# A change to a kernel

A Trainium2 kernel in raw Bass. Each change is traced through the code before it is run; then its result is given, and at the end why.

## The inputs

The reference program's inputs, by name, type and shape:

~~~text
x: float32 [32, 56, 128]
ctx_768: float32 [32, 1500, 96]
g_xattn: float32 [4]
g_ffn: float32 [4]
L0_xattn_Wq: float32 [128, 128]
L0_xattn_bq: float32 [128]
L0_xattn_Wk: float32 [96, 128]
L0_xattn_bk: float32 [128]
L0_xattn_Wv: float32 [96, 128]
L0_xattn_bv: float32 [128]
L0_xattn_Wo: float32 [128, 128]
L0_xattn_bo: float32 [128]
L0_xattn_ln_gamma: float32 [128]
L0_xattn_ln_beta: float32 [128]
L0_ffn_gate_w: float32 [128, 64]
L0_ffn_gate_b: float32 [64]
L0_ffn_w1: float32 [64, 128, 512]
L0_ffn_b1: float32 [64, 512]
L0_ffn_w2: float32 [64, 512, 128]
L0_ffn_b2: float32 [64, 128]
L1_xattn_Wq: float32 [128, 1024]
L1_xattn_Wk: float32 [96, 1024]
L1_xattn_Wv: float32 [96, 1024]
L1_xattn_Wo: float32 [1024, 128]
L1_xattn_bo: float32 [128]
L1_ffn_router_w: float32 [128, 16]
L1_ffn_wg_r: float32 [16, 128, 32]
L1_ffn_wu_r: float32 [16, 128, 32]
L1_ffn_wd_r: float32 [16, 32, 128]
L1_ffn_wg_s: float32 [2, 128, 64]
L1_ffn_wu_s: float32 [2, 128, 64]
L1_ffn_wd_s: float32 [2, 64, 128]
L2_xattn_W_d2v: float32 [128, 96]
L2_xattn_b_d2v: float32 [128]
L2_xattn_W_img: float32 [128, 128]
L2_xattn_b_img: float32 [128]
L2_xattn_W_txt: float32 [128, 128]
L2_xattn_b_txt: float32 [128]
L2_xattn_W_att0: float32 [64, 128]
L2_xattn_b_att0: float32 [64]
L2_xattn_W_att1: float32 [64, 128]
L2_xattn_b_att1: float32 [64]
L2_xattn_W_f1: float32 [512, 256]
L2_xattn_b_f1: float32 [512]
L2_xattn_W_f2: float32 [128, 512]
L2_xattn_b_f2: float32 [128]
L2_ffn_gate_w: float32 [128, 8]
L2_ffn_sw_gate: float32 [128, 128]
L2_ffn_sw_up: float32 [128, 128]
L2_ffn_sw_down: float32 [128, 128]
L2_ffn_ew_gate: float32 [8, 128, 128]
L2_ffn_ew_up: float32 [8, 128, 128]
L2_ffn_ew_down: float32 [8, 128, 128]
L3_xattn_Wq: float32 [128, 128]
L3_xattn_bq: float32 [128]
L3_xattn_Wk: float32 [96, 128]
L3_xattn_bk: float32 [128]
L3_xattn_Wv: float32 [96, 128]
L3_xattn_bv: float32 [128]
L3_xattn_Wo: float32 [128, 128]
L3_xattn_bo: float32 [128]
L3_ffn_w1: float32 [512, 128]
L3_ffn_b1: float32 [512]
L3_ffn_w2: float32 [128, 512]
L3_ffn_b2: float32 [128]
~~~

## The kernel

This version passes the check below. Parts that the changes do not touch are left out, as marked.

~~~python
from contextlib import ExitStack
import numpy as np
import concourse.bass as bass
from concourse import mybir
F32 = mybir.dt.float32
F32R = mybir.dt.float32r
BF16 = mybir.dt.bfloat16
I16 = mybir.dt.int16
I32 = mybir.dt.int32
U32 = mybir.dt.uint32
ALU = mybir.AluOpType
ACT = mybir.ActivationFunctionType
AX = mybir.AxisListType
B, NQ, D = 32, 56, 128
NK, DC = 1500, 96
T = B * NQ
CH = 448
NCH = T // CH
TT = 112
NT = T // TT
# ... lines 21 to 25 left out
KT, KP = 12, 125
# ... lines 27 to 33 left out
        self.sem = nc.alloc_semaphore(name)
        self.base = 0
    def at(self, n):
        return self.base + n
class Core:
    def __init__(self, nc, ctx, d, out):
        self.nc, self.ctx, self.d, self.out = nc, ctx, d, out
        self.ps = ctx.enter_context(nc.psum_tensor("ps", [128, 8, 512], F32))
        self.xT = self.sb("xT", [D, T])
        self.xn = self.sb("xn", [D, T])
        self.OT = self.sb("OT", [D, T])
        self.J = self.sb("J", [128, 128])
        self.ones = self.sb("ones", [128, 128])
        self.ident = self.sb("ident", [128, 128])
        self.sum_row = self.sb("sum_row", [128, 2, 128])
        self.vec = self.sb("vec", [128, NVEC])
        self.tg = self.sb("tg", [128, 8])
        self.eps = self.sb("eps", [128, 1])
        self.signals, self.part = [], 0
        self.new_signals()
    def sb(self, name, shape, dt=F32, ctx=None):
        return (ctx or self.ctx).enter_context(self.nc.sbuf_tensor(name, shape, dt))
    def sig(self, name):
        s = Signal(self.nc, f"{name}_{self.part}")
        self.signals.append(s)
        return s
    def new_signals(self):
        nc, old = self.nc, self.signals
        if old:
            with nc.Block() as block:
                @block.gpsimd
                def _(pool):
                    nc.clear_and_free_semaphores([s.sem for s in old])
        self.signals = []
        self.part += 1
        self.step = {e: self.sig(f"{e}_step") for e in ("dve", "act", "pe", "pool")}
        self.queries_made, self.queries_act, self.queries_dve = (
            self.sig(f"queries_{n}") for n in ("made", "act", "dve"))
        self.attend = {n: self.sig(f"attend_{n}") for n in ATTEND_ALL}
        self.mean_ready = self.sig("mean_ready")
        self.centred = self.sig("centred")
# ... lines 75 to 80 stand in the diff
            ins.then_inc(s.sem, 1)
            s.base += 1
            eng.wait_ge(s.sem, s.base)
        return link
VECS = ["L0_bq", "L0_bo", "L0_g", "L0_b", "L1_bo", "L3_bo", "L3_b2",
        "d2v", "img", "txt", "att0", "att1", "f2"] + [f"f1_{c}" for c in range(4)] \
    + [f"ffb1_{c}" for c in range(4)]
NVEC = len(VECS)
def v(core, name, p=128):
    n = VECS.index(name)
    return core.vec[0:p, n:n + 1]
def start_up(core):
    nc, d = core.nc, core.d
    loaded, g_in = core.sig("loaded"), core.sb("g_in", [128, 8])
    consts, zeroed = core.sig("consts"), core.sig("zeroed")
    with nc.Block() as block:
        @block.sync
        def _(sp):
            sp.dma_start(core.xT[:, :], d["xT"]).then_inc(loaded.sem, 16)
            sp.dma_start(core.vec[:, :], d["vec"]).then_inc(loaded.sem, 16)
            sp.dma_start(g_in[:, :], d["gates"]).then_inc(loaded.sem, 16)
            sp.wait_ge(loaded.sem, 48)
        @block.scalar
        def _(act):
            act.wait_ge(loaded.sem, 48)
            nc.scalar.activation(core.tg[:, :], g_in[:, :], ACT.Tanh).then_inc(consts.sem, 1)
        @block.vector
        def _(dve):
            nc.vector.memset(core.J[:, :], 1.0 / D).then_inc(consts.sem, 1)
            nc.vector.memset(core.ones[:, :], 1.0).then_inc(consts.sem, 1)
            nc.vector.memset(core.eps[:, :], LN_EPS).then_inc(consts.sem, 1)
        @block.gpsimd
        def _(pool):
            nc.gpsimd.memset(core.ident[:, :], 0.0).then_inc(zeroed.sem, 1)
            pool.wait_ge(zeroed.sem, 1)
            nc.gpsimd.affine_select(out=core.ident[:, :], in_=core.ident[:, :], compare_op=ALU.not_equal,
                                    fill=1.0, base=0, pattern=[[-1, 128]],
                                    channel_multiplier=1).then_inc(consts.sem, 1)
            nc.gpsimd.memset(core.sum_row[:, :, :], 0.0).then_inc(zeroed.sem, 1)
            pool.wait_ge(zeroed.sem, 2)
            for j in range(2):
                nc.gpsimd.affine_select(out=core.sum_row[:, j, :].rearrange("p (g c) -> p g c", c=32),
                                        in_=core.sum_row[:, j, :].rearrange("p (g c) -> p g c", c=32),
                                        compare_op=ALU.not_equal, fill=1.0, base=-((DH + 1) * j + DH),
# ... lines 125 to 174 stand in the diff
    with nc.Block() as block:
        @block.vector
        def _(dve):
            link = core.linker(dve, "dve")
            link(nc.vector.scalar_tensor_tensor(out=core.xT[:, :], in0=src[:, :],
                                                scalar=core.tg[:, gate:gate + 1], in1=core.xT[:, :],
                                                op0=ALU.mult, op1=ALU.add))
def context_statistics(core, rk, amax, csum):
    nc, d = core.nc, core.d
    with ExitStack() as ctx:
        ct = core.sb("cs_ct", [KA, 2, NK], F32, ctx)
        wk = core.sb("cs_wk", [KA, D], F32, ctx)
        sq = core.sb("cs_sq", [KP, 2, KT, D], F32, ctx)
        junk = core.sb("cs_junk", [KA, NK], F32, ctx)
        am = core.sb("cs_am", [DC, B], F32, ctx)
        n2 = core.sb("cs_n2", [KP, B * KT], F32, ctx)
        w_in, normed = core.sig("cs_w_in"), core.sig("cs_normed")
        ct_in = [core.sig(f"cs_ct_in{s}") for s in range(2)]
        projected, squared, reduced, maxed, summed, ones_row = (core.sig(f"cs_{n}") for n in (
            "projected", "squared", "reduced", "maxed", "summed", "ones_row"))
        with nc.Block() as block:
            @block.sync
            def _(sp):
                sp.dma_start(wk[:, :], d["L0_WkA"]).then_inc(w_in.sem, 16)
                with sp.Fori(0, B // 2) as i:
                    for s in range(2):
                        sp.wait_ge(projected.sem, 2 * i + s + 1)
                        sp.wait_ge(maxed.sem, 2 * i + s + 1)
# ... lines 203 to 209 left out
            def _(pe):
# ... lines 211 to 213 left out
                with pe.Fori(0, B // 2) as i:
                    for s in range(2):
                        pe.wait_ge(ct_in[s].sem, 16 * i + 16)
                        pe.wait_ge(squared.sem, 2 * i + s + 1)
# ... lines 218 to 223 left out
            def _(act):
                act.sem_inc(squared.sem, 2)
                act.sem_inc(summed.sem, 2)
                act.wait_ge(ones_row.sem, 1)
                with act.Fori(0, B // 2) as i:
                    for s in range(2):
# ... lines 230 to 235 left out
                        nc.scalar.activation(sq[:, s, :, :].rearrange("p j n -> p (j n)"),
                                             core.ps[0:KP, 3 * s:3 * s + 3, :].rearrange("p b n -> p (b n)"),
                                             ACT.Square).then_inc(squared.sem, 1)
                act.wait_ge(reduced.sem, B + 2)
                nc.scalar.activation(rk[:, :], n2[:, :], ACT.Sqrt).then_inc(normed.sem, 1)
            @block.vector
            def _(dve):
                link = core.linker(dve, "dve")
                dve.sem_inc(reduced.sem, 2)
                dve.sem_inc(maxed.sem, 2)
                with dve.Fori(0, B // 2) as i:
                    for s in range(2):
# ... lines 248 to 250 left out
                        dve.wait_ge(squared.sem, 2 * i + s + 3)
                        nc.vector.tensor_reduce(n2[:, bass.ds((2 * i + s) * KT, KT)], sq[:, s, :, :],
# ... lines 253 to 257 left out
                link(nc.vector.reciprocal(rk[:, :], n2[:, :]))
                link(nc.vector.tensor_scalar(rk[:, :], rk[:, :], float(8) ** -0.5, None, ALU.mult))
def l2_norm_queries(core, qp, qn):
    nc, d = core.nc, core.d
    w_in = core.sig("l2q_w_in")
    mm1, qpd, sqd, mm2, nrm = (core.sig(f"l2q_{n}") for n in ("mm", "qp", "sq", "sum", "norm"))
    with ExitStack() as ctx:
        wq = core.sb("l2q_w", [D, D], F32, ctx)
        x2 = core.sb("l2q_x2", [D, T], F32, ctx)
        with nc.Block() as block:
# ... lines 268 to 271 left out
            def _(pe):
                pe.wait_ge(w_in.sem, 16)
                for c in range(NCH):
                    nc.tensor.matmul(core.ps[:, c, 0:CH], wq[:, :], core.xn[:, c * CH:(c + 1) * CH],
                                     start=True, stop=True).then_inc(mm1.sem, 1)
                for c in range(NCH):
                    pe.wait_ge(sqd.sem, c + 1)
                    nc.tensor.matmul(core.ps[:, 4 + c, 0:CH], core.ones[:, :], x2[:, c * CH:(c + 1) * CH],
                                     start=True, stop=True).then_inc(mm2.sem, 1)
            @block.scalar
            def _(act):
                for c in range(NCH):
                    s = slice(c * CH, (c + 1) * CH)
                    act.wait_ge(qpd.sem, c + 1)
                    nc.scalar.activation(x2[:, s], qp[:, s], ACT.Square).then_inc(sqd.sem, 1)
                act.wait_ge(sqd.sem, NCH)
                for c in range(NCH):
                    act.wait_ge(mm2.sem, c + 1)
                    nc.scalar.activation(x2[:, c * CH:(c + 1) * CH], core.ps[:, 4 + c, 0:CH],
                                         ACT.Sqrt).then_inc(nrm.sem, 1)
            @block.vector
            def _(dve):
                link = core.linker(dve, "dve")
                for c in range(NCH):
# ... lines 296 to 298 left out
                dve.wait_ge(qpd.sem, NCH)
                for c in range(NCH):
                    s = slice(c * CH, (c + 1) * CH)
                    dve.wait_ge(nrm.sem, c + 1)
                    link(nc.vector.tensor_scalar(x2[:, s], x2[:, s], 1e-12, None, ALU.max))
                    link(nc.vector.reciprocal(x2[:, s], x2[:, s]))
                    link(nc.vector.tensor_tensor(qn[:, s], qp[:, s], x2[:, s], ALU.mult))
HB = B // 2
NP = HB // 2
def attention(core, L, src, bo, scale=1.0, keep_max=True, clip=None, rk=None, dh=8, csum=None):
# ... lines 309 to 320 left out
    with outer:
        fold_weights(core, L, M, N, cq, scale, keep_max, dh, values)
        if few:
            with nc.Block() as block:
                @block.gpsimd
                def _(pool):
                    link = core.linker(pool, "pool")
# ... lines 328 to 331 left out
        for half in range(2):
            with ExitStack() as ctx:
                qp = core.sb(f"{L}_qp{half}", [KM if keep_max else KA, HB, HQ], F32, ctx)
                make_queries(core, qp, M, cq, src, scale, half)
# ... lines 336 to 339 left out
def fold_weights(core, L, M, N, cq, scale, keep_max, dh, values):
    nc, d, ps = core.nc, core.d, core.ps
    with ExitStack() as c2:
        w_in, m_mm, m_sb = (core.sig(f"{L}_{n}") for n in ("w_in", "fold_mm", "fold_sb"))
# ... lines 344 to 358 left out
        with nc.Block() as block:
            @block.sync
            def _(sp):
                for dst, name in loads:
                    sp.dma_start(dst, d[f"{L}_{name}"]).then_inc(w_in.sem, 16)
# ... lines 364 to 397 left out
def make_queries(core, qp, M, cq, src, scale, half):
    nc, ps = core.nc, core.ps
    qmm, qa, qd_ = core.queries_made, core.queries_act, core.queries_dve
    nch = NCH // 2
    with nc.Block() as block:
        @block.tensor
        def _(pe):
            with pe.Fori(0, nch) as c:
                for h in range(H):
                    w = qa if h % 2 == 0 else qd_
                    pe.wait_ge(w.sem, w.at(8 * c + h // 2 + 1))
                    nc.tensor.matmul(ps[0:KA, h % 8, 0:CH], M[:, h, :],
                                     src[:, bass.ds(c * CH + half * nch * CH, CH)],
# ... lines 411 to 416 left out
        def _(act):
            act.sem_inc(qa.sem, 4)
            with act.Fori(0, nch) as c:
                for h in range(0, H, 2):
                    act.wait_ge(qmm.sem, qmm.at(H * c + h + 1))
                    if cq is not None:
                        ins = nc.scalar.activation(place(h, c), bank(h), ACT.Identity,
                                                   bias=cq[:, h:h + 1], scale=scale)
# ... lines 425 to 446 left out
def in_parts(link, nc, parts, rest, src):
    for n, part in enumerate(parts):
        link(nc.vector.tensor_copy(part, src))
        if n < 2:
            link(nc.vector.tensor_tensor(rest, src, part, ALU.subtract))
            src = rest
def attention_normed(core, L, qn, bo, rk):
    nc, d, ps = core.nc, core.d, core.ps
# ... lines 455 to 459 left out
    S = {n: core.sig(f"{L}_{n}").sem for n in NAMES}
    KEYS0, KEYS1 = (8, 9, 10), (18, 19, 20)
    VALUES1, VALUES0 = (7, 8, 9, 10), (16, 18, 20, 22)
    with ExitStack() as ctx:
        def sb(n, shape, dt=F32, c=ctx):
            return core.sb(f"{L}_{n}", shape, dt, c)
        QS = sb("qs", [128, 2, PAIRS, T], BF16)
# ... lines 467 to 469 left out
        with ExitStack() as c1:
            turn, rest = sb("turn", [D, D], c=c1), sb("q_rest", [D, T], c=c1)
            qparts = [sb(f"q_part{n}", [D, T], BF16, c1) for n in range(3)]
            with nc.Block() as block:
                @block.sync
                def _(sp):
                    for dst, n in ((turn[:, :], "turn"), (WK[:, :], "L0_WkP"), (WVE[:, :], "L0_WvE"),
                                   (WOE[:, :, :], "L0_WoE")):
                        sp.dma_start(dst, d[n]).then_inc(S["w_in"], 16)
# ... lines 479 to 488 left out
                def _(pe):
                    pe.wait_ge(S["w_in"], 64)
                    for c in range(NCH):
# ... lines 492 to 495 left out
                def _(pool):
                    nc.gpsimd.memset(QS[:, 0, :, :].rearrange("p m n -> p (m n)").bitcast(F32), 0.0
                                     ).then_inc(S["zeroed"], 1)
                    link = core.linker(pool, "pool")
# ... lines 500 to 505 left out
                def _(dve):
                    link = core.linker(dve, "dve")
# ... lines 508 to 513 left out
                    def chunks(t):
                        return t[:, :].rearrange("p (c n) -> p c n", c=NCH)
                    in_parts(link, nc, [chunks(t) for t in qparts], chunks(rest), ps[:, 0:NCH, 0:CH])
# ... lines 517 to 521 left out
        P = sb("p", [KP, 2, HQ])
        UE, RD, UN = (sb(n, [128, 2, QV]) for n in ("ue", "rd", "un"))
        SB = [ps[:, 0:2, 0:HALF], ps[:, 2:4, 0:HALF]]
# ... lines 525 to 539 left out
        def columns(c):
            return slice(c * 500, (c + 1) * 500)
        with nc.Block() as block:
# ... lines 543 to 569 left out
            def _(pool):
# ... lines 571 to 573 left out
                def third(i, s, c):
                    pool.wait_ge(S["keys_second"], 6 * i + 3 * s + c + 1)
                    nc.gpsimd.tensor_tensor(kparts[2][:, columns(c)], krest[:, columns(c)],
                                            kparts[1][:, columns(c)], ALU.subtract
# ... lines 578 to 586 left out
            def _(pe):
                def make_keys(i, s, c):
# ... lines 589 to 592 left out
                    nc.tensor.matmul(ps[:, 6 + n % 2, 0:500], WK[:, :], CT[s][:, columns(c)],
# ... lines 594 to 675 left out
            def _(act):
                act.sem_inc(S["exped"], 2)
                act.sem_inc(S["u_copied"], 1)
                def first(i, s, c, after=True):
# ... lines 680 to 682 left out
                    nc.scalar.activation(kparts[0][:, columns(c)], ps[:, 6 + (3 * s + c) % 2, 0:500],
                                         ACT.Copy).then_inc(S["keys_first"], 1)
                def second(i, s, c):
                    act.wait_ge(S["keys_rest"], 6 * i + 3 * s + c + 3)
                    nc.scalar.activation(kparts[1][:, columns(c)], krest[:, columns(c)],
                                         ACT.Copy).then_inc(S["keys_second"], 1)
                def out(i):
                    act.wait_ge(S["projected"], i + 1)
                    nc.scalar.activation(core.OT[:, bass.ds(2 * i * NQ, 2 * NQ)], ps[:, 5, 0:2 * NQ],
                                         ACT.Identity, bias=bo).then_inc(S["out_copied"], 1)
# ... lines 693 to 723 left out
            def _(dve):
# ... lines 725 to 727 left out
                def rest_of_keys(i, s, c):
# ... lines 729 to 731 left out
                    nc.vector.tensor_tensor(krest[:, columns(c)], ps[:, 6 + (3 * s + c) % 2, 0:500],
                                            kparts[0][:, columns(c)], ALU.subtract
# ... lines 734 to 740 left out
                def norm_sums(i):
                    dve.wait_ge(S["sums_spread"], i + 1)
                    nc.vector.reciprocal(RD[:, :, :].rearrange("p s n -> p (s n)"), ps[:, 5, 0:2 * QV]
# ... lines 744 to 773 left out
def attend_half(core, tag, qp, N, bo, half, keep_max, clip, rk, ok, values, ctx):
    nc, d, ps = core.nc, core.d, core.ps
    S = core.attend
    def at(name, n):
        return S[name].sem, S[name].at(n)
    CT = [core.sb(f"{tag}_ct{s}", [KM, NK], F32, ctx) for s in range(2)]
    P = core.sb(f"{tag}_p", [KP, 2, HQ], F32, ctx)
# ... lines 781 to 801 left out
    SB = [ps[0:KP, 0:2, 0:HALF], ps[0:KP, 2:4, 0:HALF]]
# ... lines 803 to 817 left out
    with nc.Block() as block:
        @block.sync
        def _(sp):
# ... lines 821 to 829 left out
            def invert(i, s):
                sp.wait_ge(*at("u_copied", 2 * i + s + 2))
                sp.dma_start(dn[:, :], UE[DC:KA, :]).then_inc(S["den_out"].sem, 16)
                sp.wait_ge(*at("den_inverted", 2 * i + s + 1))
                sp.dma_start(RC[DC:KA, :], dr[:, :]).then_inc(S["den_in"].sem, 16)
            def body(i, prev, nxt, after):
                if prev and not values:
                    invert(i - 1, 1)
                for s in range(2):
# ... lines 839 to 844 left out
                    if s == 0 and not values:
                        invert(i, 0)
# ... lines 847 to 849 left out
            if not values:
                invert(NP - 1, 1)
# ... lines 852 to 888 left out
        def _(pe):
# ... lines 890 to 903 left out
            def turn_max(i, s):
                pe.wait_ge(*at("max_ready", 2 * i + s + 1))
                nc.tensor.transpose(ps[0:8, 6, 0:TT], mc[s][:, :], core.ident[0:TT, 0:TT]
# ... lines 907 to 926 left out
            def columns(t, j):
                return t.rearrange("p (s r j q) -> p (s r) j q", s=2, j=2, q=NQ)[:, :, j, :]
            def spread_sums(i, is_last=False):
                pe.wait_ge(*at("values_copied", 8 * i + 8 + (1 if is_last else 5)))
                pe.wait_ge(*at("u_copied", 2 * i + 3))
                for j in range(2):
                    mm = nc.tensor.matmul(columns(ps[:, 5, 0:2 * QV], j), core.sum_row[:, j, :],
                                          columns(UE[:, :, :].rearrange("p s n -> p (s n)"), j),
# ... lines 935 to 1072 left out
        def _(act):
            act.sem_inc(S["exped"].sem, 2)
            act.sem_inc(S["u_copied"].sem, 1)
            def out(i):
                act.wait_ge(*at("projected", i + 1))
                nc.scalar.activation(core.OT[:, bass.ds((2 * i + b0) * NQ, 2 * NQ)],
                                     ps[:, 5 if values else 6, 0:2 * NQ],
                                     ACT.Identity, bias=bo).then_inc(S["out_copied"].sem, 1)
# ... lines 1081 to 1088 left out
            def body(i, prev, nxt, after):
                for n in range(24):
# ... lines 1091 to 1102 left out
                    src = two(P[:, n % 2, :]) if clip is not None else SB[n % 2]
                    nc.scalar.activation(two(P[:, n % 2, :]), src, ACT.Exp,
# ... lines 1105 to 1109 left out
        def _(dve):
# ... lines 1111 to 1145 left out
            def invert(i, s):
                dve.wait_ge(*at("den_out", 32 * i + 16 * s + 16))
                nc.vector.reciprocal(dr[:, :], dn[:, :]).then_inc(S["den_inverted"].sem, 1)
# ... lines 1149 to 1155 left out
            def norm_sums(i):
                dve.wait_ge(*at("den_spread", i + 1))
                nc.vector.reciprocal(RD[:, :, :].rearrange("p s n -> p (s n)"), ps[:, 5, 0:2 * QV]
# ... lines 1159 to 1175 left out
            def body(i, prev, nxt, after):
                for k in range(24):
# ... lines 1178 to 1199 left out
                    if k == 2 and prev:
                        invert(i - 1, 1)
                    if k == 4 and prev:
                        norm(i - 1, 1)
                    if k == 14:
                        invert(i, 0)
# ... lines 1206 to 1225 left out
            else:
                invert(NP - 1, 1)
# ... lines 1228 to 1239 left out
def attention_wide(core, L, src, bo, scale):
# ... lines 1241 to 1244 left out
    S = {n: core.sig(f"{L}_{n}") for n in [*WIDE, "ones_set"]}
    with outer:
        fold_weights(core, L, M, N, cq, scale, True, 64, None)
        for half in range(2):
            with ExitStack() as ctx:
                qp = core.sb(f"{L}_qp{half}", [DC + 8, HB, HQ], F32, ctx)
                make_queries(core, qp, M, cq, src, scale, half)
                attend_wide(core, f"{L}{half}", S, qp, N, bo, half, ctx)
def attend_wide(core, tag, S, qp, N, bo, half, ctx):
    nc, d, ps = core.nc, core.d, core.ps
    b0 = half * HB
    def at(name, n):
        return S[name].sem, S[name].at(n)
    def sb(name, shape, dt=F32):
        return core.sb(f"{tag}_{name}", shape, dt, ctx)
# ... lines 1260 to 1263 left out
    CH = [sb(f"ch{s}", [KA, NK], F32R) for s in range(2)]
    CL = [sb(f"cl{s}", [DC, NK], F32R) for s in range(2)]
    CN = [sb(f"cn{s}", [KP, KT, KA]) for s in range(2)]
    P = sb("p", [KP, 2, HQ])
# ... lines 1268 to 1276 left out
    SB = [ps[0:KP, 0:2, 0:HALF], ps[0:KP, 2:4, 0:HALF]]
# ... lines 1278 to 1296 left out
    with nc.Block() as block:
        @block.sync
        def _(sp):
# ... lines 1300 to 1305 left out
            def invert(i, s):
                sp.wait_ge(*at("u_copied", 2 * i + s + 2))
                sp.dma_start(dn, UE[DC:KA, :]).then_inc(S["den_out"].sem, 16)
                sp.wait_ge(*at("den_inverted", 2 * i + s + 1))
                sp.dma_start(den.rearrange("o (t n) -> (o t) n", t=8), dr).then_inc(S["den_stored"].sem, 16)
                sp.wait_ge(*at("den_stored", 32 * i + 16 * s + 16))
                sp.dma_start(RB[:, :], den.to_broadcast([DC, HQ])).then_inc(S["den_in"].sem, 16)
            def body(i, prev, nxt, after):
                if prev:
                    invert(i - 1, 1)
                for s in range(2):
# ... lines 1317 to 1321 left out
                    if s == 0:
                        invert(i, 0)
# ... lines 1324 to 1327 left out
            invert(NP - 1, 1)
        @block.gpsimd
        def _(pool):
# ... lines 1331 to 1354 left out
            for s in range(2):
                nc.gpsimd.tensor_copy(CH[s][DC:KA, :], core.ones[DC:KA, 0:1].to_broadcast([1, NK])).then_inc(S["ones_set"].sem, 1)
# ... lines 1357 to 1382 left out
        def _(pe):
# ... lines 1384 to 1404 left out
            def score(i, n):
# ... lines 1406 to 1410 left out
                k = slice(j * KP, (j + 1) * KP)
                for a in range(2):
                    q = slice(a * HALF, (a + 1) * HALF)
# ... lines 1414 to 1459 left out
        def _(act):
            act.sem_inc(S["exped"].sem, 2)
            act.sem_inc(S["u_copied"].sem, 1)
            def out(i):
                act.wait_ge(*at("projected", i + 1))
                nc.scalar.activation(core.OT[:, bass.ds((2 * i + b0) * NQ, 2 * NQ)], ps[:, 6, 0:2 * NQ],
                                     ACT.Identity, bias=bo).then_inc(S["out_copied"].sem, 1)
# ... lines 1467 to 1486 left out
        def _(dve):
# ... lines 1488 to 1502 left out
            def invert(i, s):
                dve.wait_ge(*at("den_out", 32 * i + 16 * s + 16))
                nc.vector.reciprocal(dr, dn).then_inc(S["den_inverted"].sem, 1)
            def body(i, prev, nxt, after):
                for k in range(24):
                    if nxt:
                        chunk_max(i + 1, k // 12, k % 12)
                    if k == 3 and prev:
                        invert(i - 1, 1)
                    if k == 15:
                        invert(i, 0)
# ... lines 1514 to 1516 left out
            invert(NP - 1, 1)
    for name, n in WIDE.items():
        S[name].base += n
def uniform_if_nan(core, L, N, okays, csum, bo, ctx):
    nc, ps = core.nc, core.ps
# ... lines 1522 to 1524 left out
    badT = core.sb(f"{L}_badT", [D, T], I32, ctx)
    cm = core.sb(f"{L}_cm", [KA, B], F32, ctx)
    uo = core.sb(f"{L}_uo", [D, B], F32, ctx)
    uT = core.sb(f"{L}_uT", [D, T], F32, ctx)
    reduced, spread = core.sig(f"{L}_ok_reduced"), core.sig(f"{L}_ok_spread")
    with nc.Block() as block:
        @block.vector
        def _(dve):
            link = core.linker(dve, "dve")
# ... lines 1534 to 1536 left out
            dve.wait_ge(spread.sem, 2)
            link(nc.vector.tensor_copy(bad[:, :], ps[:, 0, 0:1]))
            link(nc.vector.tensor_scalar(uo[:, :], ps[:, 1, 0:B], bo, None, ALU.add))
            link(nc.vector.tensor_copy(badT[:, :], bad[:, 0:1].to_broadcast([D, T])))
            link(nc.vector.tensor_copy(uT[:, :].rearrange("p (b q) -> p b q", q=NQ),
                                       uo[:, :].unsqueeze(2).to_broadcast([D, B, NQ])))
            link(nc.vector.copy_predicated(core.OT[:, :], badT[:, :], uT[:, :]))
        @block.tensor
        def _(pe):
            pe.wait_ge(reduced.sem, 2)
            nc.tensor.matmul(ps[:, 0, 0:1], core.ones[:, :], row_bad[:, :], start=True,
                             stop=True).then_inc(spread.sem, 1)
            for h in range(H):
                mm = nc.tensor.matmul(ps[:, 1, 0:B], N[:, h, :], cm[:, :], start=(h == 0), stop=(h == H - 1))
            mm.then_inc(spread.sem, 1)
def top_choice(link, nc, V, im, value, index, hot, tmp, shape, last):
    p, n, e = shape
    link(nc.vector.tensor_reduce(value, V, AX.X, ALU.max))
    link(nc.vector.tensor_tensor(tmp, V, value.unsqueeze(2).to_broadcast([p, n, e]), ALU.is_equal))
    link(nc.vector.tensor_tensor(tmp, tmp, im, ALU.mult))
    link(nc.vector.tensor_reduce(index, tmp, AX.X, ALU.min))
    link(nc.vector.tensor_tensor(hot, im, index.unsqueeze(2).to_broadcast([p, n, e]), ALU.is_equal))
    if not last:
        link(nc.vector.scalar_tensor_tensor(out=V, in0=hot, scalar=-1e30, in1=V, op0=ALU.mult, op1=ALU.add))
def experts0(core, gate):
    nc, d, ps = core.nc, core.d, core.ps
# ... lines 1563 to 1566 left out
    with ExitStack() as ctx:
        def sb(n, shape, dt=F32, c=ctx):
            return core.sb(f"moe_{n}", shape, dt, c)
        gat = [sb(f"gate{k}", [TT, NT]) for k in range(TOPK0)]
        row = [sb(f"row{k}", [TT, NT], I32) for k in range(TOPK0)]
# ... lines 1572 to 1576 left out
        wt_in = [core.sig(f"moe_wt_in{s}") for s in range(NS)]
        def load_weights(eng, e2, s):
            for src, dst in ((d["L0_w1"], w1), (d["L0_w2"], w2), (d["L0_b2"], b2)):
                eng.dma_start(dst[:, s, :, :], src[bass.ds(e2, 1)].rearrange("o p e n -> (o p) e n")
                              ).then_inc(wt_in[s].sem, 16)
        with ExitStack() as c1:
            gw, gb = sb("gw", [D, E0], c=c1), sb("gb", [TT, E0], c=c1)
            xnn = sb("xnn", [TT, NT, D], c=c1)
            V, im, tmp, mask, cum = (sb(n, [TT, NT, E0], c=c1) for n in ("V", "im", "tmp", "mask", "cum"))
            hot = [sb(f"hot{k}", [TT, NT, E0], c=c1) for k in range(TOPK0)]
# ... lines 1587 to 1589 left out
            val = [sb(f"val{k}", [TT, NT], c=c1) for k in range(TOPK0)]
            idx = [sb(f"idx{k}", [TT, NT], c=c1) for k in range(TOPK0)]
            slot, ok, rf, den = (sb(n, [TT, NT], c=c1) for n in ("slot", "ok", "rf", "den"))
            put = [sb(f"put{k}", [TT, NT], I32, c=c1) for k in range(TOPK0)]
            names = ["gw_in", "zeroed", "buf_zeroed", "turned", "logits", "iota", "tri_ready",
                     "rows_copied", "routed", "counted", "exp_in", "exp_out", "put_ready", "scattered"]
            S = {n: core.sig(f"moe_{n}").sem for n in names}
            shp = (TT, NT, E0)
            with nc.Block() as block:
# ... lines 1599 to 1611 left out
                def _(pe):
                    pe.wait_ge(S["gw_in"], 48)
                    for t in range(NT):
# ... lines 1615 to 1617 left out
                    for t in range(NT):
                        nc.tensor.transpose(ps[0:TT, 2 + t // 4, (t % 4) * D:(t % 4 + 1) * D],
                                            core.xn[:, t * TT:(t + 1) * TT],
                                            core.ident[:, :]).then_inc(S["turned"], 1)
# ... lines 1622 to 1630 left out
                def _(act):
                    act.wait_ge(S["turned"], NT)
# ... lines 1633 to 1639 left out
                def _(pool):
# ... lines 1641 to 1651 left out
                    for k in range(TOPK0):
                        for t in range(NT):
# ... lines 1654 to 1657 left out
                    pool.wait_ge(S["scattered"], 16 * TOPK0 * NT)
                @block.vector
                def _(dve):
                    link = core.linker(dve, "dve")
                    dve.wait_ge(S["iota"], 1)
                    link(nc.vector.tensor_copy(im[:, :, :], imi[:, :].unsqueeze(1).to_broadcast([TT, NT, E0])))
                    dve.wait_ge(S["logits"], NT)
                    link(nc.vector.tensor_tensor(V[:, :, :], ps[0:TT, 0:2, :].rearrange(
                        "p b (t e) -> p (b t) e", e=E0), gb[:, :].unsqueeze(1).to_broadcast([TT, NT, E0]),
# ... lines 1667 to 1673 left out
                    for t in range(1, NT):
# ... lines 1675 to 1682 left out
                    link(nc.vector.reciprocal(den[:, :], den[:, :]))
# ... lines 1684 to 1700 left out
        with ExitStack() as c2:
# ... lines 1702 to 1708 left out
            S = {n: core.sig(f"moe_{n}").sem for n in names}
# ... lines 1710 to 1712 left out
            with nc.Block() as block:
# ... lines 1714 to 1723 left out
                def _(pe):
                    with pe.Fori(0, NP // NS) as i:
                        def turn_and_lift(k):
                            pe.wait_ge(S[f"x_in{k}"], 16 * i + 16)
                            pe.wait_ge(S["x_ready"], NS * i + k + 1)
                            nc.tensor.transpose(ps[:, k % 2, 0:2 * CAP], xr[:, k, :],
                                                core.ident[:, :]).then_inc(S["x_turned"], 1)
# ... lines 1731 to 1758 left out
                def _(dve):
                    dve.sem_inc(S["x_ready"], 2)
                    dve.sem_inc(S["biased"], 2)
                    with dve.Fori(0, NP // NS) as i:
                        for k in range(NS):
# ... lines 1764 to 1769 left out
                            nc.vector.tensor_tensor(
                                hb[:, k % 2, :, :], ps[:, 2 + k % 2, :].rearrange("p (n c) -> p n c", c=CAP),
                                b1[:, bass.ds(2 * n, 2), :].rearrange("p e c -> p (e c)").unsqueeze(2)
                                .to_broadcast([D, 2 * C4, CAP]), ALU.add).then_inc(S["biased"], 1)
# ... lines 1774 to 1793 left out
        with ExitStack() as c3:
            yr = [sb(f"yr{k}", [TT, NT, D], c=c3) for k in range(TOPK0)]
            S = {n: core.sig(f"moe_{n}").sem for n in ("gathered0", "gathered1", "gathered2", "mixed",
                                                        "mix_turned")}
            with nc.Block() as block:
                @block.gpsimd
                def _(pool):
                    for k in range(TOPK0):
                        for t in range(NT):
# ... lines 1803 to 1807 left out
                def _(dve):
                    link = core.linker(dve, "dve")
                    for k in range(TOPK0):
                        dve.wait_ge(S[f"gathered{k}"], 16 * NT)
                        link(nc.vector.tensor_tensor(yr[k][:, :, :], yr[k][:, :, :], gat[k][:, :].unsqueeze(2)
                                                     .to_broadcast([TT, NT, D]), ALU.mult))
# ... lines 1814 to 1816 left out
                    for g in range(4):
                        dve.wait_ge(S["mix_turned"], g + 1)
                        s = slice(g * CH, (g + 1) * CH)
# ... lines 1820 to 1823 left out
                def _(pe):
                    pe.wait_ge(S["mixed"], 1)
                    for t in range(NT):
                        mm = nc.tensor.transpose(ps[:, t // 4, (t % 4) * TT:(t % 4 + 1) * TT], yr[0][:, t, :],
                                                 core.ident[0:TT, 0:TT])
                        if t % 4 == 3:
                            mm.then_inc(S["mix_turned"], 1)
def gated_experts(core, L, n_exp, n_chunk, eps, gate):
    nc, d, ps = core.nc, core.d, core.ps
    EA = n_exp + 1
    with ExitStack() as ctx:
        def sb(n, shape, dt=F32):
            return core.sb(f"{L}f_{n}", shape, dt, ctx)
# ... lines 1837 to 1839 left out
        V, im, tmp, hot0, hot1 = (sb(n, [TT, NT, n_exp]) for n in ("V", "im", "tmp", "hot0", "hot1"))
        imi = sb("imi", [TT, n_exp], I32)
        comb = sb("comb", [TT, NT, EA])
        combT = sb("combT", [EA, T])
        mx, ix, p0, p1, den = (sb(n, [TT, NT]) for n in ("mx", "ix", "p0", "p1", "den"))
# ... lines 1845 to 1847 left out
        S = {n: core.sig(f"{L}f_{n}").sem for n in names}
        shp = (TT, NT, n_exp)
        def bc(ap):
            return ap.unsqueeze(2).to_broadcast([TT, NT, n_exp])
        with nc.Block() as block:
            @block.sync
            def _(sp):
                for dst, n in ((wr[:, :], "wr"), (ex[:, :, :], "ex"), (wg[:, :, :], "wg"),
                               (wu[:, :, :], "wu"), (wd[:, :, :], "wd")):
                    sp.dma_start(dst, d[f"{L}_{n}"]).then_inc(S["w_in"], 16)
# ... lines 1858 to 1863 left out
            def _(pe):
                pe.wait_ge(S["w_in"], 80)
                for t in range(NT):
# ... lines 1867 to 1870 left out
                for t in range(NT):
                    mm = nc.tensor.transpose(ps[0:EA, 1 + t // 4, (t % 4) * TT:(t % 4 + 1) * TT],
                                             comb[:, t, :], core.ident[0:TT, 0:TT])
# ... lines 1874 to 1879 left out
            def _(dve):
                link = core.linker(dve, "dve")
                dve.wait_ge(S["iota"], 1)
                link(nc.vector.tensor_copy(im[:, :, :], imi[:, :].unsqueeze(1).to_broadcast([TT, NT, n_exp])))
                dve.wait_ge(S["logits"], 1)
                lg = ps[0:TT, 0, 0:NT * n_exp].rearrange("p (t e) -> p t e", e=n_exp)
# ... lines 1886 to 1889 left out
                link(nc.vector.reciprocal(den[:, :], den[:, :]))
# ... lines 1891 to 1896 left out
                link(nc.vector.tensor_scalar(den[:, :], den[:, :], eps, None, ALU.add))
# ... lines 1898 to 1907 left out
        feed_forward(core, S, n_chunk, (wg, wu, wd), (sg, t1, hh), gate, ex=ex, combT=combT)
def feed_forward(core, S, n_chunk, weights, bufs, gate, ex=None, combT=None, b1=None, b2=None):
    nc, ps = core.nc, core.ps
    wg, wu, wd = weights
    sg, t1, hh = bufs
    with nc.Block() as block:
# ... lines 1914 to 1941 left out
        def _(act):
            if wu is None:
                act.sem_inc(S["hidden"], 2)
            with act.Fori(0, NCH) as i:
                for c in range(n_chunk):
                    s = c % 2
                    act.wait_ge(S["lifted"], n_of(i, c) + 1)
                    if wu is None:
                        act.wait_ge(S["lowered"], free(i, c))
                        nc.scalar.activation(hh[:, s, :], ps[:, 3 * s, 0:CH], ACT.Gelu,
                                             bias=b1[c]).then_inc(S["hidden"], 1)
# ... lines 1953 to 1982 left out
def binarized_mlp(core, gate):
    nc, d, ps = core.nc, core.d, core.ps
    with ExitStack() as ctx:
        def sb(n, shape):
            return core.sb(f"bin_{n}", shape, F32, ctx)
# ... lines 1988 to 1992 left out
        S = {n: core.sig(f"bin_{n}").sem for n in ("w_in", "signed", "binarized", "turned", "lifted",
# ... lines 1994 to 2036 left out
        self.core, self.ctx = core, ctx
# ... lines 2038 to 2040 left out
        self.inv = core.sb("bit_inv", [128, 6], F32, ctx)
# ... lines 2042 to 2044 left out
        self.turned, self.one, self.spread = (core.sig(f"bit_{n}") for n in ("turned", "one", "spread"))
    def weight(self, n):
        return list(BITS).index(n)
def quantize_weights(core, bit):
    nc, d, ps = core.nc, core.d, core.ps
    with ExitStack() as ctx:
# ... lines 2051 to 2055 left out
        w_in, summed, spread = (core.sig(f"bitw_{n}") for n in ("in", "summed", "spread"))
        with nc.Block() as block:
# ... lines 2058 to 2062 left out
            def _(pe):
                pe.wait_ge(summed.sem, 1)
                nc.tensor.matmul(ps[:, 0, 0:len(BITS)], core.ones[:, :], tot[:, :], start=True,
                                 stop=True).then_inc(spread.sem, 1)
            @block.vector
            def _(dve):
# ... lines 2069 to 2077 left out
                dve.wait_ge(spread.sem, 1)
# ... lines 2079 to 2090 left out
def input_scale(core, bit, col, p, k, weights):
    nc, ps = core.nc, core.ps
    with nc.Block() as block:
        @block.tensor
        def _(pe):
            nc.tensor.transpose(ps[0:1, 0, 0:p], col, core.ident[0:p, 0:p]).then_inc(bit.turned.sem, 1)
            pe.wait_ge(bit.one.sem, bit.one.at(1))
            nc.tensor.matmul(ps[:, 1, 0:1], core.ones[0:1, :], bit.small[0:1, 0:1], start=True,
                             stop=True).then_inc(bit.spread.sem, 1)
        @block.vector
        def _(dve):
# ... lines 2102 to 2105 left out
            dve.wait_ge(bit.spread.sem, bit.spread.at(1))
# ... lines 2107 to 2115 left out
def image_pass(core, bit, V, n_in, k, w_in, w_out, amax, isum, last=False):
    nc, d, ps = core.nc, core.d, core.ps
    tag = f"img{k}"
    first = n_in == DC
    with ExitStack() as ctx:
# ... lines 2121 to 2125 left out
        S = {n: core.sig(f"{tag}_{n}").sem for n in ("y_in0", "y_in1", "valued", "scaled", "rounded",
                                                      "lifted", "kept", "absed", "maxed")}
        inv = bit.inv[0:n_in, k:k + 1]
        with nc.Block() as block:
# ... lines 2130 to 2142 left out
            def _(act):
                if not last:
                    act.sem_inc(S["kept"], 2)
                with act.Fori(0, B // 2) as i:
                    for s in range(2):
                        n = 2 * i + s
                        if not first:
                            act.wait_ge(S["scaled"], n + 1)
                            j = bit.weight(w_in)
                            nc.scalar.activation(Y[s][:, :], V[:, bass.ds(n * NK, NK)], ACT.Identity,
                                                 scale=bit.out[:, j:j + 1],
                                                 bias=v(core, w_in)).then_inc(S["valued"], 1)
# ... lines 2155 to 2213 left out
def bit_attend(core, bit, V, FU, which):
    nc, d, ps = core.nc, core.d, core.ps
# ... lines 2216 to 2220 left out
    with ExitStack() as ctx:
# ... lines 2222 to 2225 left out
        P = core.sb(f"{tag}_p", [128, NK], F32, ctx)
# ... lines 2227 to 2229 left out
        S = {n: core.sig(f"{tag}_{n}").sem for n in
# ... lines 2231 to 2239 left out
        with nc.Block() as block:
# ... lines 2241 to 2254 left out
            def _(pe):
# ... lines 2256 to 2274 left out
                def body(i, p, nxt):
# ... lines 2276 to 2305 left out
                    nc.tensor.transpose(ps[:, 6, 0:128], OS[:, :], core.ident[:, :]).then_inc(S["o_turned"], 1)
# ... lines 2307 to 2311 left out
            def _(act):
                act.sem_inc(S["exped"], 1)
                def copy_keys(i, s):
                    act.wait_ge(S["k_made"], 2 * i + s + 1)
                    nc.scalar.activation(KTs[:, s, :].rearrange("p (a m) -> p a m", a=3),
                                         ps[:, 3:6, 0:500], ACT.Identity, scale=sc,
                                         bias=v(core, which)).then_inc(S["kt_copied"], 1)
# ... lines 2319 to 2331 left out
            def _(dve):
# ... lines 2333 to 2342 left out
                def body(i, p, nxt):
# ... lines 2344 to 2352 left out
                    nc.vector.reciprocal(sm[:, 3:4], sm[:, 1:2]).then_inc(S["inverted"], 1)
# ... lines 2354 to 2371 left out
def quantized(core, bit, link, dst, src, k, tmp, p=128):
# ... lines 2373 to 2375 left out
def bit_linear(core, bit, name, q, dst, relu, tag):
    nc, ps = core.nc, core.ps
    p, kt, outs = BITS[name]
    j = bit.weight(name)
    S = {n: core.sig(f"{tag}_{n}").sem for n in ("made", "copied")}
    no = outs // 128
    with nc.Block() as block:
# ... lines 2383 to 2394 left out
        def _(act):
            for o in range(no):
                bias = v(core, name if no == 1 else f"{name}_{o}")
                for c in range(NCH):
                    n = o * NCH + c
                    act.wait_ge(S["made"], n + 1)
                    nc.scalar.activation(dst[:, o, c * CH:(c + 1) * CH], ps[:, n % 8, 0:CH],
                                         ACT.Relu if relu else ACT.Identity, scale=bit.out[:, j:j + 1],
                                         bias=bias).then_inc(S["copied"], 1)
def bit_attention(core, amax):
    nc, ps = core.nc, core.ps
# ... lines 2406 to 2466 left out
        core = Core(nc, ctx, d, out)
# ... lines 2468 to 2521 left out
def arrange(a):
# ... lines 2523 to 2526 left out
    ctx = f["ctx_768"]
# ... lines 2528 to 2577 left out
    def spread(n_exp, n_chunk, mid):
# ... lines 2579 to 2622 left out
~~~

## The check

Each version is built for the chip and then run in the instruction-level simulator with its race detector on. The run must end, and the outputs must be finite and agree with the reference within bounds. A version can fail by a data race, a semaphore race, a deadlock, NaN or inf, wrong values, a read of memory that it has not written, or a refusal by the build. The simulator fills memory that was never written with NaN and refuses most reads of bytes that still belong to an earlier tile.

## Change 1, to the kernel above

~~~diff
--- before.py
+++ after.py
@@ -75,6 +75,8 @@
         self.squared = self.sig("squared")
         self.var_ready = self.sig("var_ready")
         self.std_ready = self.sig("std_ready")
+        self.inverse_ready = self.sig("inverse_ready")
+        self.inverse_spread = self.sig("inverse_spread")
     def linker(self, eng, which):
         s = self.step[which]
         def link(ins):
@@ -125,50 +127,79 @@
                                         pattern=[[-32, 4], [0, 32]],
                                         channel_multiplier=1).then_inc(consts.sem, 1)
 def layer_norm(core, src, dst, tag, finish=None):
-    nc = core.nc
-    mean, cen, sq, var, std = (core.mean_ready, core.centred, core.squared, core.var_ready,
-                               core.std_ready)
+    nc, ps = core.nc, core.ps
+    mean, cen, sq, var, std, inv, spread = (core.mean_ready, core.centred, core.squared, core.var_ready,
+                                            core.std_ready, core.inverse_ready, core.inverse_spread)
+    NTC = NT // NCH
     with ExitStack() as ctx:
         xc = core.sb(f"xc{tag}", [D, T], F32, ctx)
         x2 = core.sb(f"x2{tag}", [D, T], F32, ctx)
-        sd = core.sb(f"sd{tag}", [D, T], F32, ctx)
+        sd = core.sb(f"sd{tag}", [TT, NT], F32, ctx)
+        rs = core.sb(f"rs{tag}", [TT, NT], F32, ctx)
+        def columns(c):
+            return slice(c * CH, (c + 1) * CH)
+        def tiles(c):
+            return slice(c * NTC, (c + 1) * NTC)
         with nc.Block() as block:
             @block.tensor
             def _(pe):
+                def variance(c):
+                    pe.wait_ge(sq.sem, sq.at(c + 1))
+                    for n in range(c * NTC, (c + 1) * NTC):
+                        mm = nc.tensor.matmul(ps[0:TT, 4, n:n + 1], x2[:, n * TT:(n + 1) * TT], core.J[:, 0:1],
+                                              start=True, stop=True)
+                    mm.then_inc(var.sem, 1)
+                def spread_inverse(c):
+                    pe.wait_ge(inv.sem, inv.at(c + 1))
+                    for t in range(NTC):
+                        n = c * NTC + t
+                        mm = nc.tensor.matmul(ps[:, c, t * TT:(t + 1) * TT],
+                                              rs[:, n:n + 1].to_broadcast([TT, D]), core.ident[0:TT, 0:TT],
+                                              start=True, stop=True)
+                    mm.then_inc(spread.sem, 1)
                 for c in range(NCH):
-                    nc.tensor.matmul(core.ps[:, c, 0:CH], core.J[:, :], src[:, c * CH:(c + 1) * CH],
+                    nc.tensor.matmul(ps[:, c, 0:CH], core.J[:, :], src[:, columns(c)],
                                      start=True, stop=True).then_inc(mean.sem, 1)
                 for c in range(NCH):
-                    pe.wait_ge(sq.sem, sq.at(c + 1))
-                    nc.tensor.matmul(core.ps[:, 4 + c, 0:CH], core.J[:, :], x2[:, c * CH:(c + 1) * CH],
-                                     start=True, stop=True).then_inc(var.sem, 1)
+                    variance(c)
+                    if c:
+                        spread_inverse(c - 1)
+                spread_inverse(NCH - 1)
             @block.scalar
             def _(act):
+                def deviation(c):
+                    act.wait_ge(var.sem, var.at(c + 1))
+                    nc.scalar.activation(sd[:, tiles(c)], ps[0:TT, 4, tiles(c)], ACT.Sqrt,
+                                         bias=core.eps[0:TT, :]).then_inc(std.sem, 1)
                 for c in range(NCH):
                     act.wait_ge(cen.sem, cen.at(c + 1))
-                    s = slice(c * CH, (c + 1) * CH)
-                    nc.scalar.activation(x2[:, s], xc[:, s], ACT.Square).then_inc(sq.sem, 1)
-                for c in range(NCH):
-                    act.wait_ge(var.sem, var.at(c + 1))
-                    nc.scalar.activation(sd[:, c * CH:(c + 1) * CH], core.ps[:, 4 + c, 0:CH], ACT.Sqrt,
-                                         bias=core.eps[:, :]).then_inc(std.sem, 1)
+                    nc.scalar.activation(x2[:, columns(c)], xc[:, columns(c)], ACT.Square).then_inc(sq.sem, 1)
+                    if c:
+                        deviation(c - 1)
+                deviation(NCH - 1)
             @block.vector
             def _(dve):
-                link = core.linker(dve, "dve")
+                def invert(c):
+                    dve.wait_ge(std.sem, std.at(c + 1))
+                    nc.vector.reciprocal(rs[:, tiles(c)], sd[:, tiles(c)]).then_inc(inv.sem, 1)
                 for c in range(NCH):
                     dve.wait_ge(mean.sem, mean.at(c + 1))
-                    s = slice(c * CH, (c + 1) * CH)
-                    nc.vector.tensor_tensor(xc[:, s], src[:, s], core.ps[:, c, 0:CH],
+                    nc.vector.tensor_tensor(xc[:, columns(c)], src[:, columns(c)], ps[:, c, 0:CH],
                                             ALU.subtract).then_inc(cen.sem, 1)
+                link = core.linker(dve, "dve")
                 dve.wait_ge(cen.sem, cen.at(NCH))
                 for c in range(NCH):
-                    dve.wait_ge(std.sem, std.at(c + 1))
-                    s = slice(c * CH, (c + 1) * CH)
-                    link(nc.vector.reciprocal(x2[:, s], sd[:, s]))
-                    link(nc.vector.tensor_tensor(dst[:, s], xc[:, s], x2[:, s], ALU.mult))
+                    invert(c)
+                    if c:
+                        dve.wait_ge(spread.sem, spread.at(c))
+                        link(nc.vector.tensor_tensor(dst[:, columns(c - 1)], xc[:, columns(c - 1)],
+                                                     ps[:, c - 1, 0:CH], ALU.mult))
+                dve.wait_ge(spread.sem, spread.at(NCH))
+                link(nc.vector.tensor_tensor(dst[:, columns(NCH - 1)], xc[:, columns(NCH - 1)],
+                                             ps[:, NCH - 1, 0:CH], ALU.mult))
                 if finish:
                     finish(link)
-        for s in (mean, cen, sq, var, std):
+        for s in (mean, cen, sq, var, std, inv, spread):
             s.base += NCH
 def add_gated(core, src, gate):
     nc = core.nc
~~~

### Trace

1. The diff, hunk by hunk.
- Hunk 1 (`new_signals`): adds the semaphores `inverse_ready` and `inverse_spread`.
- Hunk 2, buffers: `sd` shrinks from [D, T] to [TT, NT] = [112, 16]; `rs` [112, 16] is new; `NTC` = 16 // 4 = 4.
- PE: means stay in banks 0..3. `variance(c)` writes `ps[0:TT, 4, n:n + 1]`, four matmuls, one `var` increment. `spread_inverse(c)` writes bank c columns t*112..(t+1)*112, waits on `inv`, increments `spread`.
- ACT: `deviation(c)` reads `ps[0:TT, 4, tiles(c)]` into `sd` and is interleaved with the Squares.
- DVE: `invert(c)` writes `rs` and increments `inv`; the final multiply reads bank c after `spread`.
- Bases: `inv` and `spread` also advance by NCH.

2. Constants and counts. T = 32*56 = 1792, NCH = 4, NT = 16. Chunk c holds tiles 4c..4c+3, and 4*112 = 448 = CH, so tile and chunk boundaries agree. Per call: `mean` 4, `cen` 4, `sq` 4, `var` 4 (one per `variance`), `std` 4, `inv` 4, `spread` 4. All match `s.base += NCH`. The new signals go through `self.sig`, so `new_signals` clears and recreates them with the rest. How many semaphores are live at the peak is set by lines left out.

3. Shapes and values. `variance`: lhsT `x2[:, n*TT:(n+1)*TT]` is [128, 112], rhs `core.J[:, 0:1]` is [128, 1] filled with 1/D, so the output is [112, 1], the mean of squares per token, matching `ps[0:TT, 4, n:n + 1]`. Sqrt with `core.eps[0:TT, :]` spans 112 partitions on input, bias and output. `spread_inverse`: lhsT is [112, 128] with every column equal to `rs[:, n]`, rhs is `ident[0:TT, 0:TT]`; out[m, j] = rs[j, n], shape [128, 112]. This is the inverse deviation of token n*112 + j on every partition, in column t*112 + j of bank c, which the multiply pairs with `xc[:, columns(c)]`. The arithmetic is right.

4. Operand legality. The broadcast lhsT keeps partitions in dim 0 and has step 0 along the free dim; whether a stationary operand may have step 0 the Trainium skill does not say, so this stays open as a build risk. Both matmul operands start at partition 0. The DVE multiply has one PSUM input. All matmuls use `start=True, stop=True`, so cleared written-bits harm no accumulation; the data of neighbouring columns stays.

5. Program orders, unrolled.
- PE: mean0..3, var0, var1, spread0, var2, spread1, var3, spread2, spread3.
- ACT: Sq0, Sq1, dev0, Sq2, dev1, Sq3, dev2, dev3.
- DVE: cen0..3, inv0, inv1, mul0, inv2, mul1, inv3, mul2, mul3.

6. Deadlock? var0 needs Sq0, var1 needs Sq1, both issued before dev0. spread0 needs inv0, which needs dev0, which needs var0 and follows Sq1 (cen1, issued before inv0). var2 needs Sq2, after dev0. dev1 needs var1, already done. inv1 needs dev1; mul0 needs spread0; spread1 needs inv1. var3 needs Sq3; dev2 needs var2; inv2, spread2 follow; mul1 needs spread1. dev3 needs var3, which on PE follows spread1 and needs only inv1. inv3, mul2, spread3, mul3 follow. Every wait is met; no cycle.

7. Banks 0..3, mean reused for the spread. spread(c) overwrites bank c, which cen(c) read. spread(c) waits `inv.at(c + 1)`; DVE passes `dve.wait_ge(cen.sem, cen.at(NCH))` before inv0, so all four subtractions have completed. Closed. mul(c) reads bank c after `spread.at(c + 1)`, incremented by the last of the four matmuls; matmuls complete in program order per the Trainium skill, "TensorE: Matmul & The Clock Gate". While mul0 reads bank 0, PE writes banks 4 and 1 only.

8. SBUF buffers. `sd[:, tiles(c)]` is written by dev(c) and read by inv(c) after `std.at(c + 1)`. `rs[:, n]` is written by inv(c) and read by spread(c) after `inv.at(c + 1)`. `x2` chunk c is written by Sq(c) and read after `sq.at(c + 1)`; DVE no longer writes `x2`. `xc` is read by DVE after the `cen.at(NCH)` wait. Each byte has a writer under its own name before its first read. If `dst` were `src`, mul(c) would follow all reads of `src` through `mean` and `cen`.

9. Bank 4. Before the change, chunk c had its own bank, `core.ps[:, 4 + c, 0:CH]`, and needed no further wait. Now all chunks share bank 4 on partitions 0..111. Is dev(c)'s read kept apart from var(c+1)'s write?
- dev0 reads columns 0..3 after `var.at(1)`. var1 writes columns 4..7 after `sq.at(2)`, raised by Sq1, which precedes dev0 on ACT. dev0 waits only for `var` 1, not 2. var1 does not wait on `std`. Sq1's completion releases var1 just as ACT moves on to dev0. Neither is ordered before the other.
- dev1 reads columns 4..7 after `var.at(2)`. var2 writes columns 8..11 after `sq.at(3)` (Sq2, before dev1) and after spread0, which depends only on inv0 and dev0. Unordered against dev1.
- dev2 reads columns 8..11; var3 writes 12..15 after `sq.at(4)` and spread1 (inv1, dev1). Unordered against dev2.
- dev3 has no later writer in bank 4.
The columns are disjoint, but the bank and quadrants are the same. The Trainium skill, "PSUM — Partial Sum Buffer", states that a TensorE write and a ScalarE read on one bank and quadrant collide even at different addresses, and that guarding must be by bank and quadrant. No printed line orders these three pairs. This is a PSUM bank conflict.

10. Semaphore races. Each new semaphore has one incrementing engine and is waited on at rising values: `inv` by PE at 1..4, `spread` by DVE at `spread.at(c)` for c = 1..3 and `spread.at(NCH)`. Each value is met by exactly one increment. The `var` increment sits on the last matmul, not on a trailing nop. Moving `core.linker` down alters no count.

11. Weighing. Counts, values, deadlock and SBUF reads close. The missing order between var1 and dev0 in bank 4 follows from the printed lines on every call, first in the first `layer_norm`, and recurs for the next two chunks. A refusal of the step-0 stationary operand would come earlier but is only possible, and no printed line establishes it. The forecast is a data race, as a PSUM bank conflict in bank 4.

Verdict before the run: it fails with a data race (chance of passing: 22 in 100).

### Result

The version failed with a data race.

~~~text
PsumBankConflict: PSUM bank conflict (core 0): Activation READ(ps) and the earlier PE WRITE(ps) both use PSUM bank 4, partitions 0-31, and nothing orders them: the earlier instruction is PE instruction #396 and engine Activation is only synchronized with PE instructions through #392.
Prior Instruction I-322 :  PE Matmult out=[dt.float32@ps_set+2055:[[4096, 112], [1, 1]]] in=[dt.float32@J_set:[[128, 128], [1, 1]], dt.float32@x2a0_set+784:[[1792, 128], [1, 112]]] start_tensor_calc=True stop_tensor_calc=True tile_size=(128, 128) tile_position=(0, 0)  update:S[var_ready_1]++1
Current Instruction I-360 : ACT Activation wait:S[var_ready_1]>=1 out=[dt.float32@sda0_set:[[16, 112], [1, 4]]] in=[dt.float32@ps_set+2048:[[4096, 112], [1, 4]], dt.float32@eps_set:[[1, 112], [1, 1]], 1, 0] func=ActivationFunctionType.Sqrt  update:S[std_ready_1]++1
~~~

## Trying a fix

Step 9 found it. Current I-360 is `deviation(0)`, offset 2048, waiting `var_ready_1` >= 1 (PE #392); prior I-322, offset 2055, is tile 7, `variance(1)`'s last matmul, PE #396. Each chunk needs its own bank again, `4 + c`, for writer and reader; this keeps the interleaving.

~~~diff
--- before.py
+++ after.py
@@ -147,5 +147,5 @@
                     pe.wait_ge(sq.sem, sq.at(c + 1))
                     for n in range(c * NTC, (c + 1) * NTC):
-                        mm = nc.tensor.matmul(ps[0:TT, 4, n:n + 1], x2[:, n * TT:(n + 1) * TT], core.J[:, 0:1],
+                        mm = nc.tensor.matmul(ps[0:TT, 4 + c, n:n + 1], x2[:, n * TT:(n + 1) * TT], core.J[:, 0:1],
                                               start=True, stop=True)
                     mm.then_inc(var.sem, 1)
@@ -170,5 +170,5 @@
                 def deviation(c):
                     act.wait_ge(var.sem, var.at(c + 1))
-                    nc.scalar.activation(sd[:, tiles(c)], ps[0:TT, 4, tiles(c)], ACT.Sqrt,
+                    nc.scalar.activation(sd[:, tiles(c)], ps[0:TT, 4 + c, tiles(c)], ACT.Sqrt,
                                          bias=core.eps[0:TT, :]).then_inc(std.sem, 1)
                 for c in range(NCH):
~~~

Chunk c's four variances go to bank `4 + c`, and `deviation(c)`, its only reader, waits for the last of them. Banks 4 to 7 exist and were used by the old code; means and spreads stay in banks 0 to 3. No count, wait or buffer size changes. The build already accepted the step-0 stationary operand. What remains is a later fault that the stop at the first conflict hid, such as wrong values or a `finish` in left-out lines. Chance of passing: 90 in 100.

The patched version passed the check.

The run confirms that one bank per chunk removes the conflict with every wait left as it was; the patched version was not run on a chip. The patch cures the fault and keeps the interleaving, at the price of using banks 5 to 7 again. "Each chunk needs its own bank again" is too strong: in bank 4, a PE wait on `std.at(c)` before each later `variance(c)` would also order the pair (not run).

## Why change 1 failed

The rule comes from the Trainium skill, "PSUM — Partial Sum Buffer": a TensorE write and a ScalarE read in one bank and quadrant collide even at disjoint columns. Before the change, `core.ps[:, 4 + c, 0:CH]` gave each chunk its own bank, so no wait was needed between one chunk's Sqrt and the next chunk's matmul. A chip would be harmed too where the accesses overlap: that page reports `PSUM_COLLISION` and mostly wrong data for the reader.

The trace in hindsight. Step 9 decided it, naming dev0 against var1 in bank 4.

Step 7's "While mul0 reads bank 0, PE writes banks 4 and 1 only" holds for the failing version: spread2 waits on inv2, which follows the linked mul0, so until mul0 ends PE gets no further than var2, spread1 and var3. In the patched version var2 and var3 go to banks 6 and 7, again apart from bank 0.

Step 4's doubt over the step-0 stationary operand is settled for the build and the simulator: the kernel built, and the patched version keeps the line; on a chip it was not run. Step 2 left the semaphore peak to omitted lines; the build accepted it.

To carry over. When a change packs per-chunk matmul outputs into columns of one PSUM bank, check that each ScalarE or VectorE access to that bank is ordered against the other chunks' matmuls in the same quadrants as well as its own chunk's; disjoint columns in one bank and quadrant do not separate them.
